# A change to a kernel

A Trainium2 kernel in raw Bass. Each change is traced through the code before it is run; then its result is given, and at the end why.

## The inputs

From the reference program:

~~~python
kernel_name = 'mk_dlrm_tower_d1_rec_r8_039e06'
~~~

The reference program's inputs, by name, type and shape:

~~~text
dense_ctx: float32 [512, 16]
ids: int32 [512, 32]
tbl_0: float32 [125000, 64]
tbl_1: float32 [1000, 64]
tbl_2: float32 [1250, 64]
tbl_3: float32 [125000, 64]
tbl_4: float32 [12500, 64]
tbl_5: float32 [1000, 64]
tbl_6: float32 [1000, 64]
tbl_7: float32 [1250, 64]
tbl_8: float32 [12500, 64]
tbl_9: float32 [1250, 64]
tbl_10: float32 [1250, 64]
tbl_11: float32 [125000, 64]
tbl_12: float32 [1250, 64]
tbl_13: float32 [1250, 64]
tbl_14: float32 [1000, 64]
tbl_15: float32 [1250, 64]
tbl_16: float32 [12500, 64]
tbl_17: float32 [1000, 64]
tbl_18: float32 [1000, 64]
tbl_19: float32 [1250, 64]
tbl_20: float32 [1000, 64]
tbl_21: float32 [12500, 64]
tbl_22: float32 [1250, 64]
tbl_23: float32 [12500, 64]
tbl_24: float32 [12500, 64]
tbl_25: float32 [1250, 64]
tbl_26: float32 [1250, 64]
tbl_27: float32 [1000, 64]
tbl_28: float32 [12500, 64]
tbl_29: float32 [1250, 64]
tbl_30: float32 [1250, 64]
tbl_31: float32 [1000, 64]
W_top1: float32 [272, 512]
b_top1: float32 [512]
W_top2: float32 [512, 256]
b_top2: float32 [256]
W_top3: float32 [256, 1]
L0_rec_W0: float32 [128, 1024]
L0_rec_b0: float32 [128]
L0_rec_W1: float32 [128, 4096]
L0_rec_b1: float32 [128]
~~~

## The kernel

This version passes the check below.

~~~python
from contextlib import ExitStack
import numpy as np
import concourse.bass as bass
from concourse import mybir
B, F, DE, H = 512, 32, 64, 128
P = 128
NC = B // P
HF = F // 2
NS = HF // 2
NX = HF * HF
NBK = 2 * NS
BW = HF + 4
NP = NBK * BW
NQ = 4
CW = NP // NQ
TB = HF + 1
NT = NBK // NQ * TB
NN = NT + 1
BP = P // 2
KB = 4
NK = BP // KB
XW = HF + NS
PPS = 3
F1, F2 = 512, 256
DC = 16
NG = 8
NDT = (NN + 3) // 4
DK = 9
def bank_uses():
    uses = [("x", 0, g) for g in range(NG)]
    for c in range(NC):
        for k in range(NK):
            if c == 0:
                uses += [("d", 0, n) for n in coefficient_groups(k)]
            if c < NC - 1 and k % 2:
                uses.append(("x", c + 1, k // 2))
    return uses
def coefficient_groups(k):
    if k < DK:
        return range(0)
    first = 2 * (k - DK)
    return range(first, NDT if k == NK - 1 else first + 2)
def build(nc, ids, tables, near_a, near_b, cross_a, cross_b, w1t, w0z, b0, b1, ctxt, wt1, bt1, wt2, bt2, wt3, out):
    f32, i32 = mybir.dt.float32, mybir.dt.int32
    ALU, ACT = mybir.AluOpType, mybir.ActivationFunctionType
    with ExitStack() as ctx:
        def sb(name, shape, dt=f32):
            return ctx.enter_context(nc.sbuf_tensor(name, shape, dt))
        def sem(name):
            return ctx.enter_context(nc.semaphore(name))
        xt_n, u_n = BP * 2 * XW, CW * P
        U_AT = 2 * xt_n
        D_AT = U_AT + u_n
        MAIN_N = U_AT + 2 * u_n
        main = sb("main", [P, MAIN_N])
        XT = main[:, 0:U_AT].rearrange("p (c b m) -> p c b m", c=2, m=2 * XW)
        U = main[:, U_AT:MAIN_N].rearrange("p (c n h b) -> p c n h b", c=2, h=2, b=BP)
        W1T = main[:, U_AT:U_AT + F * H].rearrange("p (m o) -> p m o", m=F)
        near_at = U_AT + F * H
        NEAR, NEAR_B = [main[:, near_at + i * NQ * NN:near_at + (i + 1) * NQ * NN].rearrange("p (q n) -> p q n", q=NQ)
                        for i in range(2)]
        cross_at = near_at + 2 * NQ * NN
        CROSS, CROSS_B = [main[:, cross_at + i * NX:cross_at + (i + 1) * NX] for i in range(2)]
        assert cross_at + 2 * NX <= D_AT and NN <= CW
        D = main[:, D_AT:D_AT + NN * P].rearrange("p (n q m) -> p n q m", q=NQ, m=F)
        coef = sb("coef", [P, NN * H])
        DT = coef[:, :].rearrange("p (n o) -> p n o", o=H)
        FX = coef[:, 0:F * NX].rearrange("p (m n) -> p m n", m=F)
        def in_main(at, dims):
            return bass.AP(main[:, 0:1].tensor, at, [[MAIN_N, P]] + dims)
        def in_fx(at, dims):
            return bass.AP(coef[:, 0:1].tensor, at, [[NN * H, P]] + dims)
        PP = sb("PP", [P, PPS, KB, NP])
        W0Z = sb("W0Z", [P, 8, H])
        ZT = sb("ZT", [P, 2, B])
        XG = sb("XG", [P, 2, F + 1, DE])
        WT1, WT1C, WT2 = sb("WT1", [P, 2, F1]), sb("WT1C", [DC, F1]), sb("WT2", [P, 4, F2])
        H1 = XG[:, 0, 0:F, :].rearrange("p f d -> p (f d)").rearrange("p (k b) -> p k b", k=4)
        spent = PP[:, 0:2].rearrange("p s b n -> p (s b n)")
        H2 = spent[:, 0:2 * B].rearrange("p (k b) -> p k b", k=2)
        Y = spent[0:1, 2 * B:3 * B]
        CTX = sb("CTX", [DC, B])
        ident = sb("ident", [P, P])
        idx = sb("idx", [P, NC, F], i32)
        b0s, b1s = sb("b0s", [P, 1]), sb("b1s", [P, 1])
        b64 = sb("b64", [P, 2])
        bt1s, bt2s, wt3s = sb("bt1s", [P, 4]), sb("bt2s", [P, 2]), sb("wt3s", [P, 2])
        psum = ctx.enter_context(nc.psum_tensor("psum", [P, 8, 512], f32))
        bank = [psum[:, i, :] for i in range(8)]
        ids_in, cross_in, near_in, small_in = sem("ids_in"), sem("cross_in"), sem("near_in"), sem("small_in")
        w1_in = [sem(f"w1_in{i}") for i in range(4)]
        w0z_in, mlp_in = sem("w0z_in"), sem("mlp_in")
        id_zero, id_done = sem("id_zero"), sem("id_done")
        gathered = [sem(f"gathered{i}") for i in range(NQ)]
        zeroed = sem("zeroed")
        cross_sum, near_sum, b_sum = sem("cross_sum"), sem("near_sum"), sem("b_sum")
        v_mm, v_ev = sem("v_mm"), sem("v_ev")
        moved = sem("moved")
        dt_mm = sem("dt_mm")
        pair_act, pair_dve = sem("pair_act"), sem("pair_dve")
        x_mm = sem("x_mm")
        xt_full, wrapped = sem("xt_full"), sem("wrapped")
        pp_ready, e_ready = sem("pp_ready"), sem("e_ready")
        t_mm, u_ev = sem("t_mm"), sem("u_ev")
        z_mm, z_ev = sem("z_mm"), sem("z_ev")
        h1_mm, h1_ev, h2_mm, h2_ev = sem("h1_mm"), sem("h1_ev"), sem("h2_mm"), sem("h2_ev")
        y_mm, y_ev, out_done = sem("y_mm"), sem("y_ev"), sem("out_done")
        pair_uses = bank_uses()
        pair_bank, pair_out, counts = {}, {}, {pair_act: 0, pair_dve: 0}
        for i, use in enumerate(pair_uses):
            by = pair_dve if use[0] == "d" and use[2] % 2 else pair_act
            counts[by] += 1
            pair_bank[use] = 4 + i % 2
            pair_out[use] = by, counts[by]
        pair_before = dict(zip(pair_uses[2:], pair_uses))
        def coefficient_slot(n):
            return coef[:, 4 * n * H:min(4 * n + 4, NN) * H]
        block = ctx.enter_context(nc.Block())
        @block.sync
        def _(sp):
            sp.dma_start(idx[:, :, :], ids).then_inc(ids_in, 16)
            sp.dma_start(CROSS, cross_a).then_inc(cross_in, 16)
            sp.dma_start(CROSS_B, cross_b).then_inc(cross_in, 16)
            for i in range(4):
                sp.dma_start(W1T[:, 8 * i:8 * i + 8, :], w1t[:, 8 * i:8 * i + 8, :]).then_inc(w1_in[i], 16)
            sp.dma_start(W0Z[:, :, :], w0z).then_inc(w0z_in, 16)
            sp.dma_start(WT1[:, :, :], wt1[0:2 * P, :].rearrange("(k p) n -> p k n", p=P)).then_inc(mlp_in, 16)
            sp.dma_start(WT1C[:, :], wt1[2 * P:, :]).then_inc(mlp_in, 16)
            sp.dma_start(WT2[:, :, :], wt2.rearrange("(k p) n -> p k n", p=P)).then_inc(mlp_in, 16)
            sp.wait_ge(y_ev, 1)
            sp.dma_start(out.rearrange("b o -> o b"), Y[:, :]).then_inc(out_done, 16)
            sp.wait_ge(out_done, 16)
        @block.gpsimd
        def _(pool):
            pool.memset(ident[:, :], 0.0).then_inc(id_zero, 1)
            pool.wait_ge(id_zero, 1)
            pool.affine_select(out=ident[:, :], in_=ident[:, :], compare_op=ALU.not_equal, fill=1.0, base=0,
                               pattern=[[-1, P]], channel_multiplier=1).then_inc(id_done, 1)
            pool.wait_ge(ids_in, 16)
            for c in range(NC):
                if c >= 2:
                    pool.wait_ge(wrapped, c - 1)
                for f in range(F):
                    if c and f % 8 == 0:
                        pool.wait_ge(gathered[f // 8], 128 * c)
                    if c >= 2 and f % 4 == 0:
                        pool.wait_ge(x_mm, NG * (c - 2) + f // 4 + 1)
                    pool.indirect_dma_start(
                        out=XG[:, c % 2, f, :], out_offset=None, in_=tables[f],
                        in_offset=bass.IndirectOffsetOnAxis(ap=idx[:, c, f:f + 1], axis=0),
                    ).then_inc(gathered[f // 8], 16)
        @block.vector
        def _(dve):
            v = nc.vector
            dve.wait_ge(cross_in, 32)
            v.tensor_tensor(CROSS, CROSS, CROSS_B, ALU.add).then_inc(cross_sum, 1)
            ends = PP[:, :, :, :].rearrange("p s b (n w) -> p (s b) n w", w=BW)
            v.memset(ends[:, :, 0:1, BW - 1], 1.0).then_inc(zeroed, 1)
            v.memset(ends[:, :, 1:NBK, BW - 1], 0.0).then_inc(zeroed, 1)
            v.memset(NEAR[:, 1:NQ, NT:NN], 0.0).then_inc(zeroed, 1)
            dve.wait_ge(near_in, 48)
            for q, n in ((0, HF), (1, 0)):
                v.tensor_tensor(NEAR[:, q::2, n:NT], NEAR[:, q::2, n:NT], NEAR_B[:, q::2, n:NT], ALU.add).then_inc(near_sum, 1)
            dve.wait_ge(small_in, 96)
            v.tensor_scalar_mul(b64[:, 0:1], b0s[:, :], float(DE)).then_inc(b_sum, 1)
            v.tensor_scalar_mul(b64[:, 1:2], b1s[:, :], float(DE)).then_inc(b_sum, 1)
            def move(half, second):
                if half == 0:
                    m0, mm, jj, ss = HF, 1, NX + HF, (NX if second else HF)
                    base = 0
                else:
                    m0, mm, jj, ss = 0, HF, NX + 1, (NX if second else 1)
                    base = HF * NX
                turn = 1 if half else -1
                for s in range(1 if second else 0, NS + 1):
                    if s == NS:
                        parts = (0, 4), (4, NS)
                    else:
                        cut = HF - s if half else s
                        parts = (0, cut), (cut, HF)
                    for j0, j1 in parts:
                        if j1 == j0:
                            continue
                        if s == NS:
                            q, n, step = 2 * half + j0 // 4, HF, TB
                        else:
                            q, n, step = 2 * half + s // 4, s % 4 * TB + j0, 1
                        d = in_main(D_AT + n * P + q * F + m0, [[1, HF], [step * P, j1 - j0]])
                        other = (j0 + turn * s) % HF
                        off = base + j0 * (jj - ss) + other * ss
                        last = v.tensor_tensor(d, d, in_fx(off, [[mm, HF], [jj, j1 - j0]]), ALU.add)
                        if (s, j1) == (NS, NS):
                            last.then_inc(moved, 1)
                        yield
            def moves(half):
                yield from move(half, False)
                dve.wait_ge(moved, 3 - 2 * half)
                yield from move(half, True)
            def wrap_field(c):
                dve.wait_ge(gathered[0], 128 * (c + 1))
                v.tensor_copy(XG[:, c % 2, F, :], XG[:, c % 2, 0, :]).then_inc(wrapped, 1)
            dve.wait_ge(v_ev, F + HF)
            for _ in moves(1):
                pass
            wrap_field(0)
            def repeat(c):
                dve.wait_ge(*pair_out["x", c, NG - 1])
                at = (c % 2) * xt_n
                v.tensor_copy(in_main(at, [[2 * XW, BP], [NS + F, 2], [1, NS]]),
                              in_main(at + HF, [[2 * XW, BP], [NS, 2], [1, NS]])).then_inc(xt_full, 1)
                dve.wait_ge(xt_full, c + 1)
            def products(c, k):
                n = NK * c + k
                if n >= PPS:
                    dve.wait_ge(t_mm, n - PPS + 1)
                pp = PP[:, n % PPS].rearrange("p b (s w) -> p b s w", w=BW)
                x0 = (c % 2) * xt_n + KB * k * 2 * XW + NS
                for g in range(2):
                    at = x0 + g * HF
                    v.tensor_tensor(pp[:, :, g * NS:(g + 1) * NS, 0:HF],
                                    in_main(at, [[2 * XW, KB], [0, NS], [1, HF]]),
                                    in_main(at, [[2 * XW, KB], [2 * g - 1, NS], [1, HF]]), ALU.mult)
                x = XT[:, c % 2, KB * k:KB * k + KB, NS:NS + F].rearrange("p b (g m) -> p b g m", g=2)
                v.tensor_tensor(pp[:, :, :, HF].rearrange("p b (g m) -> p b g m", g=2),
                                x[:, :, :, 0:NS], x[:, :, :, NS:HF], ALU.mult).then_inc(pp_ready, 1)
            repeat(0)
            products(0, 0)
            rest = moves(0)
            dve.wait_ge(v_ev, 2 * F)
            for c in range(NC):
                for k in range(1, NK):
                    products(c, k)
                    if c == 0:
                        for _ in range(4):
                            next(rest, None)
                        for n in coefficient_groups(k):
                            if pair_out["d", 0, n][0] is pair_dve:
                                dve.wait_ge(dt_mm, n + 1)
                                slot = coefficient_slot(n)
                                v.tensor_copy(slot, bank[pair_bank["d", 0, n]][:, 0:slot.shape[1]]).then_inc(pair_dve, 1)
                    if k == NK - 2 and c < NC - 1:
                        wrap_field(c + 1)
                if c < NC - 1:
                    repeat(c + 1)
                    products(c + 1, 0)
            for k in (1, 3):
                dve.wait_ge(h1_mm, k + 1)
                v.tensor_scalar(H1[:, k, :], bank[k], bt1s[:, k:k + 1], 0.0, ALU.add, ALU.max).then_inc(h1_ev, 1)
            dve.wait_ge(h2_mm, 2)
            v.tensor_scalar(H2[:, 1, :], bank[5], bt2s[:, 1:2], 0.0, ALU.add, ALU.max).then_inc(h2_ev, 1)
        @block.scalar
        def _(act):
            a = nc.scalar
            def copy(dst, src):
                return a.activation(dst, src, ACT.Copy)
            for dst, src in ((NEAR[:, :, 0:NT], near_a), (NEAR_B[:, :, 0:NT], near_b), (NEAR[:, 0, NT:NN], b0)):
                act.dma_start(dst, src).then_inc(near_in, 16)
            for dst, src in ((b0s[:, :], b0), (b1s[:, :], b1), (bt1s[:, :], bt1), (bt2s[:, :], bt2),
                             (wt3s[:, :], wt3), (CTX[:, :], ctxt)):
                act.dma_start(dst, src).then_inc(small_in, 16)
            for m in range(F):
                act.wait_ge(v_mm, m + 1)
                copy(FX[:, m, :], bank[m % 4][:, 0:NX]).then_inc(v_ev, 1)
            for m in range(F):
                act.wait_ge(v_mm, F + m + 1)
                copy(D[:, :, :, m].rearrange("p n q -> p q n"),
                     bank[m % 4][:, 0:NQ * NN].rearrange("p (q n) -> p q n", q=NQ)).then_inc(v_ev, 1)
            def dt_out(n):
                if pair_out["d", 0, n][0] is pair_act:
                    act.wait_ge(dt_mm, n + 1)
                    slot = coefficient_slot(n)
                    copy(slot, bank[pair_bank["d", 0, n]][:, 0:slot.shape[1]]).then_inc(pair_act, 1)
            def x_out(c, g):
                act.wait_ge(x_mm, NG * c + g + 1)
                src = bank[pair_bank["x", c, g]].rearrange("p (m b) -> p b m", m=4)
                xt = XT[:, c % 2]
                at = NS + 4 * g
                copy(xt[0:64, :, at:at + 4], src[0:64, 0:BP, :])
                n = 4 if g < NG - 1 else 3
                last = copy(xt[64:128, :, at + 1:at + 1 + n], src[64:128, BP:P, 0:n])
                if n == 3:
                    last = copy(xt[64:128, :, NS:NS + 1], src[64:128, BP:P, 3:4])
                last.then_inc(pair_act, 1)
            def e_columns(n):
                c, k = divmod(n, NK)
                act.wait_ge(*pair_out["x", c, NG - 1])
                if n >= PPS:
                    act.wait_ge(t_mm, n - PPS + 1)
                copy(PP[:, n % PPS].rearrange("p b (s w) -> p b s w", w=BW)[:, :, :, HF + 1:HF + 3],
                     XT[:, c % 2, KB * k:KB * k + KB, NS:NS + F].rearrange("p b (s w) -> p b s w", w=2)).then_inc(e_ready, 1)
            for g in range(NG):
                x_out(0, g)
            e_columns(0)
            e_columns(1)
            act.wait_ge(b_sum, 2)
            def moments_out(c, k):
                n = NK * c + k
                act.wait_ge(t_mm, n + 1)
                if c == 1 and k == 0:
                    act.wait_ge(dt_mm, NDT)
                if c >= 2 and k == 0:
                    act.wait_ge(z_mm, c - 1)
                copy(U[:, c % 2, :, :, KB * k:KB * k + KB].rearrange("p n h i -> p h n i"),
                     psum[:, 2 * (n % 2):2 * (n % 2) + 2, 0:KB * CW].rearrange("p h (i n) -> p h n i", i=KB)).then_inc(u_ev, 1)
            def z_out(c):
                act.wait_ge(z_mm, c + 1)
                a.activation(ZT[:, 1, P * c:P * c + P], bank[6][:, 0:P], ACT.Identity, bias=b64[:, 1:2]).then_inc(z_ev, 1)
                a.activation(ZT[:, 0, P * c:P * c + P], bank[7][:, 0:P], ACT.Identity, bias=b64[:, 0:1]).then_inc(z_ev, 1)
            for c in range(NC):
                for k in range(NK):
                    moments_out(c, k)
                    if c == 0:
                        for n in coefficient_groups(k):
                            dt_out(n)
                    if c < NC - 1 and k % 2:
                        x_out(c + 1, k // 2)
                    if c < NC - 1 and k == NK - 1:
                        e_columns(NK * c + k + 1)
                        e_columns(NK * c + k + 2)
                    elif k < NK - 2:
                        e_columns(NK * c + k + 2)
                if c:
                    z_out(c - 1)
            z_out(NC - 1)
            for k in (0, 2):
                act.wait_ge(h1_mm, k + 1)
                a.activation(H1[:, k, :], bank[k], ACT.Relu, bias=bt1s[:, k:k + 1]).then_inc(h1_ev, 1)
            act.wait_ge(h2_mm, 1)
            a.activation(H2[:, 0, :], bank[4], ACT.Relu, bias=bt2s[:, 0:1]).then_inc(h2_ev, 1)
            act.wait_ge(y_mm, 1)
            copy(Y[:, :], bank[6][0:1, :]).then_inc(y_ev, 1)
        @block.tensor
        def _(pe):
            mm, transpose = nc.tensor.matmul, nc.tensor.transpose
            for n in range(2 * F):
                m = n % F
                if n == 0:
                    pe.wait_ge(cross_sum, 1)
                if n == F:
                    pe.wait_ge(near_sum, 2)
                    pe.wait_ge(zeroed, 3)
                if n < F and m % 8 == 0:
                    pe.wait_ge(w1_in[m // 8], 16)
                if n >= 4:
                    pe.wait_ge(v_ev, n - 3)
                cols, pairs = (NX, CROSS) if n < F else (NQ * NN, NEAR.rearrange("p q n -> p (q n)"))
                mm(bank[m % 4][:, 0:cols], W1T[:, m, :], pairs, start=True, stop=True).then_inc(v_mm, 1)
            def coefficients(n):
                pe.wait_ge(*pair_out[pair_before["d", 0, n]])
                if n == 0:
                    pe.wait_ge(moved, 4)
                to = bank[pair_bank["d", 0, n]]
                for i in range(min(4, NN - 4 * n)):
                    last = transpose(to[:, i * P:(i + 1) * P], D[:, 4 * n + i].rearrange("p q m -> p (q m)"), ident[:, :])
                last.then_inc(dt_mm, 1)
            def x_group(c, g):
                if g == 0:
                    pe.wait_ge(gathered[0], 128 * (c + 1))
                if g % 2 and g < 7:
                    pe.wait_ge(gathered[g // 2 + 1], 128 * (c + 1))
                if g == 7:
                    pe.wait_ge(wrapped, c + 1)
                if (use := ("x", c, g)) in pair_before:
                    pe.wait_ge(*pair_out[pair_before[use]])
                for i in range(4):
                    last = transpose(bank[pair_bank[use]][:, i * P:(i + 1) * P],
                                     XG[:, c % 2, 4 * g + i:4 * g + i + 2, :].rearrange("p f d -> p (f d)"), ident[:, :])
                last.then_inc(x_mm, 1)
            pe.wait_ge(id_done, 1)
            for g in range(NG):
                x_group(0, g)
            def moments(c, k):
                n = NK * c + k
                pe.wait_ge(pp_ready, n + 1)
                pe.wait_ge(e_ready, n + 1)
                if n == 0:
                    pe.wait_ge(v_ev, 2 * F)
                if n >= 2:
                    pe.wait_ge(u_ev, n - 1)
                for i in range(KB):
                    for q in range(NQ):
                        for h in range(2):
                            lo = BP * h
                            last = mm(bank[2 * (n % 2) + h][F * q:F * q + F, i * CW:i * CW + CW],
                                      XT[lo:lo + BP, c % 2, KB * k + i, NS:NS + F],
                                      PP[lo:lo + BP, n % PPS, i, q * CW:q * CW + CW], start=True, stop=True)
                last.then_inc(t_mm, 1)
            def contract(c):
                if c:
                    pe.wait_ge(z_ev, 2 * c)
                z1, z0 = bank[6][:, 0:P], bank[7][:, 0:P]
                pe.wait_ge(u_ev, NK * (c + 1))
                if c == 0:
                    pe.wait_ge(w0z_in, 16)
                for n in range(8):
                    mm(z0, W0Z[:, n, :], U[:, c % 2, n // 2 * BW + TB + n % 2].rearrange("p h b -> p (h b)"),
                       start=n == 0, stop=n == 7)
                    yield
                for n in range(NN):
                    if c == 0 and n % 4 == 0:
                        pe.wait_ge(*pair_out["d", 0, n // 4])
                    at = n // TB * BW + n % TB if n < NT else BW - 1
                    last = mm(z1, DT[:, n, :], U[:, c % 2, at].rearrange("p h b -> p (h b)"), start=n == 0, stop=n == NN - 1)
                    if n == NN - 1:
                        last.then_inc(z_mm, 1)
                    yield
            for c in range(NC):
                last_chunk = contract(c - 1) if c else iter(())
                for k in range(NK):
                    moments(c, k)
                    for _ in range(4):
                        next(last_chunk, None)
                    if c == 0:
                        for n in coefficient_groups(k):
                            coefficients(n)
                    if c < NC - 1 and k % 2:
                        x_group(c + 1, k // 2)
                for _ in last_chunk:
                    pass
            for _ in contract(NC - 1):
                pass
            pe.wait_ge(mlp_in, 48)
            pe.wait_ge(z_ev, 2 * NC)
            for k in range(4):
                cols = slice(k * P, (k + 1) * P)
                mm(bank[k], WT1[:, 0, cols], ZT[:, 0, :], start=True, stop=False)
                mm(bank[k], WT1[:, 1, cols], ZT[:, 1, :], start=False, stop=False)
                mm(bank[k], WT1C[:, cols], CTX[:, :], start=False, stop=True).then_inc(h1_mm, 1)
            pe.wait_ge(h1_ev, 4)
            for n in range(2):
                for k in range(4):
                    last = mm(bank[4 + n], WT2[:, k, n * P:(n + 1) * P], H1[:, k, :], start=k == 0, stop=k == 3)
                last.then_inc(h2_mm, 1)
            pe.wait_ge(h2_ev, 2)
            for k in range(2):
                last = mm(bank[6][0:1, :], wt3s[:, k:k + 1], H2[:, k, :], start=k == 0, stop=k == 1)
            last.then_inc(y_mm, 1)
def kernel(**inputs):
    import concourse.bacc as bacc
    from concourse.bass_utils import run_bass_kernel_spmd
    a = {n: np.asarray(x) for n, x in inputs.items()}
    w0 = a["L0_rec_W0"].reshape(H, F, F)
    i, j = [], []
    for q in range(NQ):
        g = q // 2
        for block in range(4):
            s = 4 * (q % 2) + block
            for n, shift in [(n, s) for n in range(HF)] + [(s, NS)]:
                i.append(HF * g + n)
                j.append(HF * g + (n + (shift if g else -shift)) % HF)
    arrays = {
        "ids": a["ids"].reshape(NC, P, F).transpose(1, 0, 2),
        **{f"tbl_{f}": a[f"tbl_{f}"] for f in range(F)},
        "near_a": w0[:, i, j].reshape(H, NQ, NT), "near_b": w0[:, j, i].reshape(H, NQ, NT),
        "cross_a": w0[:, :HF, HF:].reshape(H, NX), "cross_b": w0[:, HF:, :HF].transpose(0, 2, 1).reshape(H, NX),
        "w1t": a["L0_rec_W1"].reshape(H, F, H).transpose(2, 1, 0),
        "w0z": w0.reshape(H, F, 4, 8).transpose(2, 1, 3, 0).reshape(P, 8, H),
        "b0": a["L0_rec_b0"].reshape(H, 1), "b1": a["L0_rec_b1"].reshape(H, 1),
        "ctxt": a["dense_ctx"].T, "wt1": a["W_top1"], "bt1": a["b_top1"].reshape(4, P).T,
        "wt2": a["W_top2"], "bt2": a["b_top2"].reshape(2, P).T, "wt3": a["W_top3"].reshape(2, P).T,
    }
    arrays = {n: np.ascontiguousarray(x) for n, x in arrays.items()}
    nc = bacc.Bacc("TRN2", target_bir_lowering=False, num_devices=1)
    d = {n: nc.dram_tensor(f"in_{n}", x.shape, mybir.dt.from_np(x.dtype), kind="ExternalInput").ap()
         for n, x in arrays.items()}
    out = nc.dram_tensor("out", (B, 1), mybir.dt.float32, kind="ExternalOutput").ap()
    build(nc, d["ids"], [d[f"tbl_{f}"] for f in range(F)], d["near_a"], d["near_b"], d["cross_a"], d["cross_b"],
          d["w1t"], d["w0z"], d["b0"], d["b1"], d["ctxt"], d["wt1"], d["bt1"], d["wt2"], d["bt2"], d["wt3"], out)
    r = run_bass_kernel_spmd(nc, [{f"in_{n}": x for n, x in arrays.items()}], core_ids=[0])
    return r.results[0]["out"]
~~~

## The check

Each version is built for the chip and then run in the instruction-level simulator with its race detector on. The run must end, and the outputs must be finite and agree with the reference within bounds. A version can fail by a data race, a semaphore race, a deadlock, NaN or inf, wrong values, a read of memory that it has not written, or a refusal by the build. The simulator fills memory that was never written with NaN and refuses most reads of bytes that still belong to an earlier tile.

## Change 1, to the kernel above

~~~diff
--- before.py
+++ after.py
@@ -408,12 +408,14 @@
                 last_chunk = contract(c - 1) if c else iter(())
                 for k in range(NK):
                     moments(c, k)
-                    for _ in range(4):
+                    if k % 2 == 0:
+                        continue
+                    for _ in range(8):
                         next(last_chunk, None)
                     if c == 0:
-                        for n in coefficient_groups(k):
+                        for n in (*coefficient_groups(k - 1), *coefficient_groups(k)):
                             coefficients(n)
-                    if c < NC - 1 and k % 2:
+                    if c < NC - 1:
                         x_group(c + 1, k // 2)
                 for _ in last_chunk:
                     pass
~~~

### Trace

1. The diff, hunk by hunk (one hunk, PE program only).
   - After `moments(c, k)`, even `k` now takes `continue`. This skips the contraction steps, `coefficients` and `x_group` for that trip.
   - Odd `k` advances `last_chunk` by 8 instead of 4. It touches banks 6 and 7 and reads U, W0Z and DT.
   - Odd `k` at c = 0 issues `coefficients` for groups of k-1, then of k. It touches banks 4 and 5, `dt_mm`, and the `pair_act`/`pair_dve` waits.
   - `x_group` loses its `k % 2` test, which the `continue` now supplies.

2. Does the order on banks 4 and 5 still match `bank_uses()`? With NN = 69, NDT = 18 and DK = 9, `coefficient_groups` gives k=9: 0,1; k=10: 2,3; k=11: 4,5; and so on to k=14: 10,11; k=15: 12..17. The table lists x(1,0) at k=1, x(1,1) at k=3, x(1,2) at k=5, x(1,3) at k=7, then d0, d1, x(1,4) at k=9, d2, d3 at k=10, and d4, d5, x(1,5) at k=11. PE now issues d0, d1, x(1,4), then d2, d3, d4, d5, x(1,5). The sequence is identical, so `pair_bank`, `pair_out` and `pair_before` still describe PE's order. This closes.

3. Contraction steps: the total pulled per chunk is 8 trips × 8 = 64, as 16 × 4 = 64 was. The generator has 8 + 69 = 77 steps, and `for _ in last_chunk` drains the rest. For c = 0 the iterator is empty, so nothing changes in the first chunk.

4. First trips at c = 0. PE runs `moments(0,0)`, `moments(0,1)`, then `x_group(1,0)`. `moments(0,1)` needs `pp_ready` ≥ 2 and `e_ready` ≥ 2. DVE issues `products(0,1)` without waiting on `dt_mm` or `x_group(1,·)`; ACT issues `e_columns(1)` before its loop. No coefficient group exists before k = 9, so trips 0 to 8 only alter work that was already empty on even k. They close.

5. Trip k = 9. PE: `moments(0,9)`, `coefficients(0)`, `coefficients(1)`, `x_group(1,4)`. `coefficients(0)` waits `moved` ≥ 4. The `moves(0)` generator yields 17 in its first pass and 16 in its second, 33 in all. DVE pulls 4 per trip from k = 1, which is 32 by k = 8, and the last falls at the start of k = 9's pulls. That precedes DVE's own `dve.wait_ge(dt_mm, n + 1)` for n = 1 (value 2). PE then raises `dt_mm` to 2, and DVE copies slot 1 and goes on.

6. Trip k = 10 on each engine. PE: `moments(0,10)` needs `pp_ready` ≥ 11, which `products(0,10)` supplies, then `continue`. `coefficients(2)` and `coefficients(3)` are now deferred behind `moments(0,11)`.
   ACT: `moments_out(0,10)` waits `t_mm` ≥ 11, which arrives, then `dt_out(2)` waits `dt_mm` ≥ 3.
   DVE: `products(0,10)`, four empty `next(rest, None)`, then n = 3, which is odd and hence `pair_dve`: `dve.wait_ge(dt_mm, n + 1)`, value 4. `dt_mm` stands at 2.

7. Question: can PE reach `coefficients(3)` while DVE stands at `dt_mm` ≥ 4? PE's next instruction group is `moments(0,11)`, opening with `pe.wait_ge(pp_ready, n + 1)`, value 12. `pp_ready` is raised once per `products` call; `products(0,0)` to `products(0,10)` give 11. The twelfth comes from `products(0,11)`, which DVE's program places in trip k = 11, after the `dt_mm` wait of trip 10. The sequencer issues no later instruction past an unmet wait in its program, and no other engine increments `pp_ready` or `dt_mm`. So PE waits on DVE and DVE on PE.

8. Is ACT's part of the ring a second obstacle? `e_columns(11)` is issued at ACT's k = 9 trip, so `e_ready` reaches 12, and `u_ev` ≥ 10 is met by `moments_out(0,9)`. Thus ACT does not block `moments(0,11)`; it merely stalls at `dt_out(2)` too. The DVE-PE cycle alone is decisive.

9. Remaining places: later pairs k = 12/13 and 14/15 have the same shape (groups 6,7 and 10,11), but are never reached. No shape, operand or allocation changed, so the build has nothing new to refuse on the printed lines. No memory access became unordered before the stall, since the bank order and every wait in `coefficients` and `x_group` are kept.

10. Weighing: the cycle is independent of timing: `pp_ready` at 11 against 12, and `dt_mm` at 2 against 4. It is met at c = 0, k = 10/11, before any output. The forecast is a hang with PE, DVE and ACT all waiting.

Verdict before the run: it deadlocks (chance of passing: 2 in 100).

### Result

The version deadlocked.

~~~text
DeadlockException: Deadlock detected!
simulate(): machine quiescent with 18 timeline(s) still parked — deadlock:
  core 0 I-1106: parked on SemWait { wait: SyncWait { sync_type: semaphore, id: 123, ant_name: Some("dt_mm"), wait_mode: sem_ge_imm, wait_value: Some(3), wait_reg: None }, receive_overhead_ns: 8 }
  core 0 I-2068: parked on SemWait { wait: SyncWait { sync_type: semaphore, id: 129, ant_name: Some("pp_ready"), wait_mode: sem_ge_imm, wait_value: Some(12), wait_reg: None }, receive_overhead_ns: 12 }
  core 0 I-381: parked on SemWait { wait: SyncWait { sync_type: semaphore, id: 128, ant_name: Some("wrapped"), wait_mode: sem_ge_imm, wait_value: Some(2), wait_reg: None }, receive_overhead_ns: 8 }
  core 0 I-620: parked on SemWait { wait: SyncWait { sync_type: semaphore, id: 123, ant_name: Some("dt_mm"), wait_mode: sem_ge_imm, wait_value: Some(4), wait_reg: None }, receive_overhead_ns: 7 }
[cut]
~~~

## Trying a fix

Step 7 found it: `pp_ready` 12 is PE's wait, `dt_mm` 4 DVE's; `dt_mm` 3 is ACT's and `wrapped` 2 Pool's, both downstream. Either PE can issue even groups early or DVE can defer their copies past the next `products`; deferring keeps the change's pairing.

~~~diff
--- before.py
+++ after.py
@@ -234,5 +234,5 @@
                         for _ in range(4):
                             next(rest, None)
-                        for n in coefficient_groups(k):
+                        for n in (*coefficient_groups(k - 1), *coefficient_groups(k)) if k % 2 else ():
                             if pair_out["d", 0, n][0] is pair_dve:
                                 dve.wait_ge(dt_mm, n + 1)
~~~

DVE now issues `products(0, 11)` before waiting for `dt_mm` 4, so PE passes `pp_ready` 12; pairs 12/13 and 14/15 behave alike. ACT's `e_columns(11)`, `e_columns(13)` and `e_columns(15)` precede its stalls in even trips. PE's wait for d5's bank needs DVE's copy of d3, whose transposes come earlier. Bank order, counts and storage stay unchanged. The remaining risk is a hidden fault in later chunks, where contraction starts after `moments(c, 1)`; its waits all have earlier producers. Chance of passing: 94 in 100.

The patched version passed the check.

The pass confirms that the DVE-PE cycle is gone and that no hidden fault shows in later chunks, though not on a chip, where the patched version was not run. The patch cures the fault and keeps PE's pairing. DVE copies groups 3, 7 and 11 one trip later.

## Why change 1 failed

The rule comes from the code: engines that wait on each other must meet their paired work in compatible program order. The original kernel was protected because PE issued each k's groups before the next `moments`, so DVE's copies of trip k never waited for work behind `products` of trip k + 1. The waits are in the program itself, so a chip would hang too (not run).

The trace in hindsight. The forecast of a hang was right, and step 7 decided it.

The recount agrees: 18 groups, 33 yields from `moves(0)` with the last one pulled at k = 9, and 64 contraction steps pulled of 77. Step 8's numbers also hold: `e_ready` reaches 12 and `u_ev` the required 10. ACT adds nothing to the cycle, and the patched version passes with ACT's `dt_out` calls still in the even trips.

Step 9's later pairs, k = 12/13 and 14/15, were never reached in the failing version. The patched version runs them, with DVE's copies for the even trip moved to the odd one.

To carry over. When one engine's share of a loop is batched over two trips, check every other engine that still waits per trip: its wait for the deferred work must not stand before the increment the batching engine needs to reach that work.
